# A change to a kernel

A Trainium2 kernel in raw Bass. Each change is traced through the code before it is run; then its result is given, and at the end why.

## The inputs

From the reference program:

~~~python
kernel_name = 'mk_gnn_resnorm_d4_gnn_r16_69f51c'
~~~

The reference program's inputs, by name, type and shape:

~~~text
x: float32 [6250, 128]
src: int32 [206250]
dst: int32 [206250]
edge_attr_16: float32 [206250, 16]
L0_gnn_W: float32 [128, 128]
L0_gnn_edge_w: float32 [16, 128]
L0_gnn_b: float32 [128]
L1_gnn_W_l: float32 [128, 128]
L1_gnn_b_l: float32 [128]
L1_gnn_W_r: float32 [128, 128]
L2_gnn_weight: float32 [128, 128]
L2_gnn_bias: float32 [128]
L3_gnn_gcn_w: float32 [128, 128]
L3_gnn_gcn_b: float32 [128]
L3_gnn_lin_w: float32 [128, 128]
L3_gnn_lin_b: float32 [128]
L3_gnn_gate_w: float32 [128, 128]
L3_gnn_gate_b: float32 [128]
L3_gnn_bn_gamma: float32 [128]
L3_gnn_bn_beta: float32 [128]
~~~

## The kernel

This version passes the check below. Parts that the changes do not touch are left out, as marked.

~~~python
from contextlib import ExitStack
import concourse.bass as bass
from concourse import mybir
F32 = mybir.dt.float32
F16 = mybir.dt.float16
I32 = mybir.dt.int32
ALU = mybir.AluOpType
ACT = mybir.ActivationFunctionType
AX = mybir.AxisListType
N = 6250
E = 206250
D = 128
ED = 16
P = 128
NB = -(-N // P)
NP = NB * P
T8 = 8
SN = 32
NH = 2 * max(-(-E // (2 * T8 * P)), NP // (2 * SN) + 1)
NI = NH // 2
T = NH * T8
WIN = 64
NA = NP // SN
NPR = SN // 2
KW = 2 * NB
GP = 4
GA = NPR // GP
AW = GP * KW
SL = 128
BL = P // NPR
NPB = -(-NP // (2 * P))
QE = 512
QN = T * P // QE
FE = 16
FN = QE // FE
NG = 4
LAG = 4
ET = -(-E // P)
FAR = 16384
YW = NP + WIN
BT = 7
NT = NB // BT
CH = 16
CN = CH * SN
NPAIR = NP // (2 * CN)
TAIL = NP - 2 * NPAIR * CN
SCALE = 1024.0
LAST = N - (NB - 1) * P
NCH = 2 * NPAIR + 1
XT_CUT = NT // 2 + 1
CB = CN // P
TURNS = [(NT + 1 - s) // 2 for s in range(2)]
(W_L0, W_L1, W_R1, W_L2, W_GCN, W_LIN, W_GATE) = range(7)
(B_L0, B_L1, B_L2, B_GCN, B_LIN, B_GATE, BN_GAMMA, BN_BETA) = range(8)
def build(nc, xT_d, x_d, ea_d, src_d, dst_d, next_d, edges_d, firstq_d, first16_d, half_d, w_d, vec_d, out_d):
    ctx = ExitStack()
    with ctx:
        def sb(name, shape, dt=F32):
            return ctx.enter_context(nc.sbuf_tensor(name, shape, dt))
        def sem(name):
            return ctx.enter_context(nc.semaphore(name))
        xw_d = nc.dram_tensor("xw", [NP, D], F32, kind="Internal").ap()
        at_d = nc.dram_tensor("at", [NA, P, NB * SN], F16, kind="Internal").ap()
        x3_d = nc.dram_tensor("x3", [NP, D], F32, kind="Internal").ap()
        deg_d = nc.dram_tensor("node_degrees", [NPB * 2 * P], F32, kind="Internal").ap()
# ... lines 66 to 69 left out
        ident = sb("ident", [P, P])
# ... lines 71 to 74 left out
        BIG = sb("big", [P, 2 * CH * NB * SN], F16)
        big_at = [0]
        def part(shape, dt):
            n = 1
            for s in shape[1:]:
                n *= s
            size = n * (2 if dt == F32 or dt == I32 else 1)
            a = BIG[0:shape[0], big_at[0]:big_at[0] + size]
            big_at[0] += size
            if dt != F16:
                a = a.bitcast(dt)
            if len(shape) == 3:
                a = a.rearrange("p (a b) -> p a b", b=shape[2])
            return a
        gath = part([P, NG * T8, D], F32)
        msg = part([P, 2 * T8, D], F32)
        hot_win = part([P, 2 * T8, WIN], F32)
        assert big_at[0] <= CH * NB * SN
        hot_lo = part([P, 2 * NPR, P], F16)
        hot_key = part([P, 2 * NPR, KW], F16)
        edge_w = part([P, T8, D], F32)
        ea = part([P, NG, P], F32)
        rel = part([P, T], F32)
        half_i = part([P, NH], I32)
        src_i = part([P, T], I32)
        lokeyT = part([P, NPB, 2 * P], F16)
        win_tab = part([1, NH], I32)
        dst_i = part([P, T], I32)
        next_i = part([P, T], I32)
        less = part([P, T], F32)
        assert big_at[0] <= 2 * CH * NB * SN, big_at[0]
        scratch = hot_lo.rearrange("p t f -> p (t f)").bitcast(F32)
        firstq_i = scratch[:, 0:QN].bitcast(I32)
        firstq_f = scratch[:, QN:2 * QN]
        first16_i = hot_key.rearrange("p t f -> p (t f)")[:, 0:2 * NPB * FN].bitcast(I32).rearrange("p (b j) -> p b j", j=FN)
        first16_f = scratch[:, 2 * QN:2 * QN + NPB * FN].rearrange("p (b j) -> p b j", j=FN)
        at = [BIG[:, 0:CH * NB * SN], BIG[:, CH * NB * SN:]]
        yT = sb("yT", [P, YW])
        parts = yT[:, 0:NP].bitcast(F16).rearrange("p (s b f) -> p s b f", s=2, f=D)
        tmp = sb("tmp", [P, 5, BT * D])
        stage = tmp[:, 0:4, :].rearrange("p a b -> p (a b)")[:, 0:NB * SN].bitcast(F16).rearrange("p (h n) -> p h n", h=2)
        flat = tmp[:, :, :].rearrange("p a b -> p (a b)")
        xn = [tmp[:, k, :].rearrange("p (b f) -> p b f", f=D) for k in (0, 1)]
        xs = [tmp[:, k, :].rearrange("p (b f) -> p b f", f=D) for k in (2, 3)]
        xnT = tmp[:, 4, :].rearrange("p (b f) -> p b f", f=D)
        aggT, zpre, zT, gate = ([flat[:, (2 * k + c) * CN:(2 * k + c + 1) * CN] for c in range(2)] for k in range(4))
        bn_row = flat[:, 0:4 * D].rearrange("p (k f) -> p k f", f=D)
        prep = flat[:, 4 * BT * D:4 * BT * D + 7 * P].rearrange("p (k e) -> p k e", e=P)
        hi_i = prep[:, 0, :].bitcast(I32)
        lo_key = prep[:, 1:3, :]
        key_raw, key_up = prep[:, 3, :], prep[:, 3, :]
        unused = prep[:, 4:7, :]
        g_deg = sb("g_deg", [P, 2, NB])
        fast_deg = sb("fast_deg", [P, 2, NB])
# ... lines 129 to 139 left out
        valid = sb("valid", [P, 1])
        pair_dst = sb("pair_dst", [P, NPB])
        pair_key = sb("pair_key", [P, NPB])
        before_q = sb("before_q", [P, NPB])
        before_16 = sb("before_16", [P, NPB])
# ... lines 145 to 154 left out
        rows_d = nc.dram_tensor("rows", [NP, 2 * D], F16, kind="Internal").ap()
# ... lines 156 to 164 left out
        PB = ctx.enter_context(nc.psum_tensor("pb", [P, 8, 512], F32))
        cols = PB[:, 7, 0:P + KW]
        s_in = {n: sem("in_" + n) for n in ("w", "edge_w", "xT0", "xT1", "vecs", "src", "edges", "firsts", "rows", "x")}
        s_const = sem("consts_made")
        s_rowxw, s_rowev = sem("xw_mm"), sem("xw_evac")
# ... lines 170 to 176 left out
        s_tp = sem("slots_turned")
        s_lk = sem("lokeyT_ready")
        s_xb = sem("x_plus_bias")
        s_gath = [sem(f"gathered{h}") for h in range(NG)]
        s_seen = sem("wait_over")
        s_ea = [sem(f"ea_in{h}") for h in range(NG)]
        s_ew = sem("ew_done")
        s_msg = sem("msg_done")
        s_hotw = sem("hot_win_done")
        s_win = sem("win_mm")
        s_add = sem("yT_added")
        s_hot = sem("hot_ready")
        s_amm = sem("a_mm")
        s_aev = sem("a_evac")
        s_sd = sem("sdeg_mm")
        s_ast = [sem(f"a_stored{h}") for h in range(2)]
        s_degst, s_degin = sem("pair_deg_stored"), sem("deg_in")
        s_fin = {n: sem("l0_" + n) for n in ("mm", "add", "stats")}
        def sems(prefix, names):
            return {n: sem(prefix + n) for n in names.split()}
        s_norm = sems("norm_", "sqrt recip ready")
        s_walk = {1: sems("walk1_", "xn0 xn1 xs0 xs1 hi0 hi1 lo tp0 tp1 xnT lin yb0 yb1 y"),
# ... lines 199 to 201 left out
        S = sems("dense_", "at0 at1 main0 main1 evac0 evac1 lin0 lin1 y0 y1 stats0 stats1")
# ... lines 203 to 216 left out
        BN_SRC = {1: x, 2: y, 3: y, 4: y}
        SRC_SCALE = {2: src_l2, 3: src_l3}
        WGT = {1: W_L1, 2: W_L2, 3: W_GCN}
        DST_SCALE = {1: scale_l1, 2: dst_l2, 3: dst_l3}
        ON_SCALE = {1: on_l1, 2: on_l2, 3: on_l3}
        def walk(eng, fn):
            with eng.Fori(0, NT // 2) as p:
                for s in range(2):
                    fn(2 * p + s, s, p)
            if NT % 2:
                fn(NT - 1, 0, NT // 2)
        def walk_ahead(eng, ahead, fn):
            assert NT % 2
            ahead(0, 0, 0)
            with eng.Fori(0, NT // 2) as p:
                ahead(2 * p + 1, 1, p)
                fn(2 * p, 0, p)
                ahead(2 * p + 2, 0, p + 1)
                fn(2 * p + 1, 1, p)
            fn(NT - 1, 0, NT // 2)
        def of(k, c, p):
            return (k - 1) * (NPAIR + 1 - c) + p
        def blocks(a, t):
            return a[:, bass.ds(t * BT, BT), :]
        def chunks(eng, fn):
            with eng.Fori(0, NPAIR) as p:
                fn(p, (0, 1), CB)
            fn(NPAIR, (0,), TAIL // P)
# ... lines 245 to 249 left out
        def off(eng):
            eng.wait_ge(s_off, 11)
            return eng.value_load(off_i[0:1, 0:1], min_val=0, max_val=1)
        def general_sync(sp, k, g_off):
            g = s_g[k]
            before = max(k - 1, 0)
            with sp.If(g_off > 0):
                if k == 0:
                    sp.wait_ge(s_ew, 2 * NH)
                    sp.wait_ge(s_msg, 2 * NH)
                else:
                    sp.wait_ge(s_walk[k]["lo"], NT)
                    for part_of in range(2):
                        sp.dma_start(rows_d[:, part_of * D:part_of * D + D].rearrange("(b p) f -> p b f", p=P), parts_v[part_of]).then_inc(g["table"], 16)
                with sp.Fori(0, NH) as n:
# ... lines 265 to 267 left out
                    if k == 0:
                        sp.dma_start(ea[:, 0, :], ea_d[bass.ds(n, 1), :, :].rearrange("o p n -> (o p) n")).then_inc(g["in"], 16)
                sp.wait_ge(g["done"], before + 1)
        def general_pool(pool, k, g_off):
            g = s_g[k]
            before = max(k - 1, 0)
            with pool.If(g_off > 0):
                if k > 0:
                    pool.wait_ge(g["table"], 32 * (before + 1))
                with pool.Fori(0, NH) as n:
                    pool.wait_ge(g["in"], before * NH * loads(k) + n * loads(k) + loads(k))
                    pool.sem_inc(s_seen, 1)
                    for t in range(T8):
                        nc.gpsimd.indirect_dma_start(g_rows[k][:, t, :], None, rows_d if k > 0 else xw_d,
                                                     bass.IndirectOffsetOnAxis(ap=g_src[:, t:t + 1], axis=0)).then_inc(g[f"gathered{k}"], 16)
        def loads(k):
            return 48 if k == 0 else 32
        def general_pe(pe, k, g_off):
            g = s_g[k]
            before = max(k - 1, 0)
            with pe.If(g_off > 0):
                with pe.Fori(0, NH) as n:
# ... lines 290 to 298 left out
                    with pe.Fori(0, NB) as b:
                        pe.wait_ge(g["hot"], before * NH * NB + n * NB + b + 1)
                        pe.wait_ge(g["sum"], before * NH * NB + n * NB + b)
                        for t in range(T8):
                            ends = {"start": t == 0, "stop": t == T8 - 1}
                            if k == 0:
                                last = nc.tensor.matmul(PB[:, 2, 0:D], g_hot[0][:, t, :], msg[:, t, :], **ends)
                            else:
                                nc.tensor.matmul(PB[:, 2, 0:P], g_rows[k][:, t, 0:D], g_hot[k][:, t, :], start=(t == 0), stop=False)
                                last = nc.tensor.matmul(PB[:, 2, 0:P], g_rows[k][:, t, D:2 * D], g_hot[k][:, t, :], start=False, stop=(t == T8 - 1))
                        if k == 0:
                            for col, hot in ((0, g_hot_src), (1, g_hot[0])):
                                for t in range(T8):
                                    last = nc.tensor.matmul(PB[:, 3, col:col + 1], hot[:, t, :], ones[:, 0:1], start=(t == 0), stop=(t == T8 - 1))
                        last.then_inc(g["mm"], 1)
                if k > 0:
                    with pe.Fori(0, NB) as b:
                        pe.wait_ge(g["block"], before * NB + b + 1)
                        pe.wait_ge(g["lin"], before * NB + b)
                        nc.tensor.matmul(PB[:, 4, 0:D], g_block, wts[:, WGT[k], :], start=True, stop=True).then_inc(g["mm"], 1)
                pe.wait_ge(g["done"], before + 1)
        def general_dve(v, k, g_off):
            g = s_g[k]
            before = max(k - 1, 0)
            with v.If(g_off > 0):
                if k == 0:
                    v.wait_ge(s_win, NH)
                    v.wait_ge(s_amm, GA * NA)
                else:
                    if k != 2:
                        v.wait_ge(s_walk[k]["y"], 2 * NT)
                    if k < 3:
                        for s in range(2):
                            v.wait_ge(s_walk[k][f"yb{s}"], TURNS[s])
# ... lines 333 to 375 left out
        def _(sp):
# ... lines 377 to 387 left out
            for t in range(T8):
                sp.dma_start(edge_w[ED * t:ED * t + ED, t, :], w_d[7, 0:ED, :]).then_inc(s_in["edge_w"], 16)
            for n in range(NG):
                sp.dma_start(ea[:, n, :], ea_d[n]).then_inc(s_ea[n], 16)
            for t in range(NT):
                sp.wait_ge(s_rowev, 2 * t + 2)
                sp.dma_start(xw_d[t * BT * P:(t + 1) * BT * P, :].rearrange("(b p) f -> p b f", p=P),
                             xwS[:, T8 * (t % 2):T8 * (t % 2) + BT, :]).then_inc(s_rowst[t % 2], 16)
            sp.dma_start(next_i, next_d).then_inc(s_in["rows"], 16)
            for n in range(NH):
                if n + NG < NH:
                    sp.wait_ge(s_ew, 2 * n + 2)
                    sp.dma_start(ea[:, n % NG, :], ea_d[n + NG]).then_inc(s_ea[n % NG], 16)
                j = n - LAG
                if 0 <= j < NA:
                    sp.wait_ge(s_aev, GA * (j + 1))
                    sp.dma_start(at_d[j], stage[:, j % 2, :]).then_inc(s_ast[j % 2], 16)
            sp.wait_ge(s_deg["pairs"], 1)
            with nc.allow_non_contiguous_dma(reason="6400 counts, once"):
                sp.dma_start(deg_d.rearrange("(b p a) -> p b a", p=P, a=2), pair_deg[:, :, :]).then_inc(s_degst, 16)
                sp.wait_ge(s_degst, 16)
                sp.dma_start(fast_deg[:, 1, :], deg_d[0:NP].rearrange("(b p) -> p b", p=P)).then_inc(s_degin, 16)
            sp.wait_ge(s_add, NH)
            sp.wait_ge(s_amm, GA * NA)
            sp.wait_ge(s_lk, NPB)
            for h in range(2):
                sp.wait_ge(s_ast[h], 16 * (NA // 2))
            g_off = off(sp)
            general_sync(sp, 0, g_off)
            for k in (1, 2, 3):
                general_sync(sp, k, g_off)
                def load(p, cs, nb):
                    for c in cs:
                        sp.wait_ge(S[f"main{c}"], of(k, c, p))
                        nh = nb * P // SN
                        sp.dma_start(at_d_of(c, nh), at_d[bass.ds(2 * CH * p + CH * c, nh), :, :].rearrange("h p n -> p h n")).then_inc(S[f"at{c}"], 16)
                def at_d_of(c, nh):
                    return at[c].rearrange("p (h n) -> p h n", h=CH)[:, 0:nh, :]
                chunks(sp, load)
            for c in range(2):
# ... lines 428 to 431 left out
            def store(t, s, p):
                sp.wait_ge(Wk[f"xn{s}"], p + 1)
                if p is NT // 2 and s == 0:
                    sp.dma_start(out_d[t * BT * P:(NB - 1) * P, :].rearrange("(b p) f -> p b f", p=P), xn[s][:, 0:BT - 1, :]).then_inc(Wk[f"st{s}"], 16)
                    sp.dma_start(out_d[(NB - 1) * P:N, :], xn[s][0:LAST, BT - 1, :]).then_inc(Wk[f"st{s}"], 16)
                else:
                    sp.dma_start(out_d[bass.ds(t * (BT * P), BT * P), :].rearrange("(b p) f -> p b f", p=P), xn[s]).then_inc(Wk[f"st{s}"], 16)
# ... lines 439 to 442 left out
        def _(pool):
            nc.gpsimd.iota(pair_dst[:, :], [[2 * P, NPB]], base=0, channel_multiplier=2, allow_small_or_imprecise_dtypes=True)
            nc.gpsimd.memset(edge_w[:, :, :], 0.0).then_inc(s_const, 1)
            nc.gpsimd.memset(ident[:, :], 0.0)
            nc.gpsimd.memset(x[:, NB - 1, :], 0.0).then_inc(s_const, 1)
# ... lines 448 to 457 left out
            nc.gpsimd.memset(eps_ln[:, 3:4], 0.0)
            nc.gpsimd.iota(valid[:, :], [[0, 1]], base=0, channel_multiplier=1, allow_small_or_imprecise_dtypes=True).then_inc(s_const, 1)
            for b in range(NPB):
                if b % 5 == 0:
# ... lines 462 to 465 left out
            def slots_in(b):
                nc.gpsimd.indirect_dma_start(slots[:, b, :, :].rearrange("p e k -> p (e k)"), None, edges_d,
                                             bass.IndirectOffsetOnAxis(ap=first_edge[:, b:b + 1], axis=0)).then_inc(s_slot[b % 2], 16)
# ... lines 469 to 476 left out
            for n in range(NH):
                if n >= NG:
                    pool.wait_ge(s_msg, 2 * (n - NG) + 2)
                    pool.sem_inc(s_seen, 1)
                for t in range(n * T8, min(n * T8 + T8, ET)):
                    nc.gpsimd.indirect_dma_start(gath[:, T8 * (n % NG) + t % T8, :], None, xw_d,
                                                 bass.IndirectOffsetOnAxis(ap=src_i[:, t:t + 1], axis=0)).then_inc(s_gath[n % NG], 16)
                if n % BL == BL // 2 and n // BL + 1 < NPB:
                    slots_in(n // BL + 1)
            g_off = off(pool)
            general_pool(pool, 0, g_off)
            for k, bias in ((1, B_L1), (2, B_L2), (3, None)):
                Wk = s_walk[k]
                if k == 1:
                    pool.wait_ge(s_prep, NPB)
                def residual(t, s, p):
                    pool.wait_ge(Wk[f"xn{s}"], p + 1)
                    if k < 3:
                        nc.gpsimd.tensor_tensor(blocks(y, t), xn[s], vecs[:, bias, :].unsqueeze(1).broadcast_to([P, BT, D]), ALU.add).then_inc(Wk[f"yb{s}"], 1)
                    else:
                        pool.dma_start(x3_d[bass.ds(t * (BT * P), BT * P), :].rearrange("(b p) f -> p b f", p=P), xn[s]).then_inc(Wk[f"st{s}"], 16)
# ... lines 498 to 502 left out
        def _(v):
# ... lines 504 to 507 left out
            for b in range(NPB):
                if b >= 4:
                    v.wait_ge(s_cut, b - 3)
                last = nc.vector.tensor_scalar(less[:, b % 4 * QN:b % 4 * QN + QN - 1], firstq_f[:, 1:QN], pair_dst[:, b:b + 1], None, ALU.is_lt, ALU.add, accum_out=before_q[:, b:b + 1]).then_inc(s_cut, 1)
                if b % 5 == 4:
                    v.wait_ge(s_cut, b + 1)
# ... lines 514 to 516 left out
            nc.vector.tensor_tensor(rel[:, :].rearrange("p (n t) -> p n t", t=T8), dst_i.rearrange("p (n t) -> p n t", t=T8),
                                    half_i.unsqueeze(2).broadcast_to([P, NH, T8]), ALU.subtract).then_inc(s_tab, 1)
            v.wait_ge(s_f16, 16 * NPB)
            nc.vector.tensor_tensor(first16_f[:, :, 1:FN], first16_i[:, :, 1:FN], pair_dst[:, :].unsqueeze(2).broadcast_to([P, NPB, FN - 1]), ALU.is_lt).then_inc(s_tab, 1)
            v.wait_ge(s_tab, 3)
            nc.vector.tensor_reduce(out=before_16[:, :], in_=first16_f[:, :, 1:FN], axis=AX.X, op=ALU.add).then_inc(s_tab, 1)
            v.wait_ge(s_tab, 4)
            nc.vector.scalar_tensor_tensor(out=before_16[:, :], in0=before_q[:, :], scalar=float(FN), in1=before_16[:, :], op0=ALU.mult, op1=ALU.add).then_inc(s_cut, 1)
            v.wait_ge(s_cut, NPB + 1)
            nc.vector.tensor_scalar(first_edge[:, :], before_16[:, :], float(2 * FE), None, ALU.mult).then_inc(s_tab, 1)
            v.wait_ge(s_const, 3)
            nc.vector.tensor_copy(ident16[:, :], ident[:, :]).then_inc(s_tab, 1)
            nc.vector.tensor_copy(cols[:, 0:P], cols_pf[:, :])
            nc.vector.tensor_copy(cols[:, P:P + KW], cols_key[:, :]).then_inc(s_tab, 1)
            v.wait_ge(s_tab, 7)
            def window_hot(n):
                at_tile = T8 * (n % 2)
                nc.vector.tensor_tensor(hot_win[:, at_tile:at_tile + T8, :], cols[:, 0:WIN].unsqueeze(1).broadcast_to([P, T8, WIN]),
                                        rel[:, n * T8:n * T8 + T8].unsqueeze(2).broadcast_to([P, T8, WIN]), ALU.is_equal).then_inc(s_hotw, 1)
            cuts = [NPB + 1]
            def cut_step(instruction):
                instruction.then_inc(s_cut, 1)
                cuts[0] += 1
            def split_slots(b):
                src_v, dst_v = slots[:, b, :, 0], slots[:, b, :, 1]
                v.wait_ge(s_slot[b % 2], 16 * (b // 2 + 1))
                cut_step(nc.vector.tensor_scalar(hi_i, src_v, 7, None, ALU.logical_shift_right))
                v.wait_ge(s_cut, cuts[0])
                if b > 0:
                    v.wait_ge(s_tp, b)
                nc.vector.scalar_tensor_tensor(out=lo_key[:, 0, :], in0=hi_i, scalar=float(-P), in1=src_v, op0=ALU.mult, op1=ALU.add)
                cut_step(nc.vector.scalar_tensor_tensor(out=key_raw, in0=dst_v, scalar=float(NB), in1=hi_i, op0=ALU.mult, op1=ALU.add))
                v.wait_ge(s_cut, cuts[0])
                cut_step(nc.vector.tensor_scalar(key_up, key_raw, pair_key[:, b:b + 1], -1.0, ALU.subtract, ALU.max))
                v.wait_ge(s_cut, cuts[0])
                nc.vector.tensor_scalar(lo_key[:, 1, :], key_up, float(KW), None, ALU.min).then_inc(s_prep, 1)
                for k, limit in enumerate((0, NB, KW)):
                    last = nc.vector.tensor_scalar(unused[:, k, :], key_up, float(limit), None, ALU.is_lt, ALU.add, accum_out=below[:, b, k:k + 1])
                cut_step(last)
                v.wait_ge(s_cut, cuts[0])
            def hots(j):
                b, c = j // BL, j % BL * NPR
                if j >= 2:
                    v.wait_ge(s_amm, GA * (j - 1))
                v.wait_ge(s_lk, b + 1)
                at_pair = NPR * (j % 2)
                nc.vector.tensor_tensor(hot_lo[:, at_pair:at_pair + NPR, :], cols[:, 0:P].unsqueeze(1).broadcast_to([P, NPR, P]),
                                        lokeyT[:, b, c:c + NPR].unsqueeze(2).broadcast_to([P, NPR, P]), ALU.is_equal)
                nc.vector.tensor_tensor(hot_key[:, at_pair:at_pair + NPR, :], cols[:, P:P + KW].unsqueeze(1).broadcast_to([P, NPR, KW]),
                                        lokeyT[:, b, P + c:P + c + NPR].unsqueeze(2).broadcast_to([P, NPR, KW]), ALU.is_equal).then_inc(s_hot, 1)
            def window_add(n):
                win_at = v.value_load(win_tab[0:1, n:n + 1], min_val=0, max_val=NP)
                v.wait_ge(s_win, n + 1)
                if n > 0:
                    v.wait_ge(s_add, n)
                where = yT[:, bass.ds(win_at, WIN)]
                nc.vector.tensor_tensor(where, where, PB[:, 2 + n % 2, 0:WIN], ALU.add).then_inc(s_add, 1)
            window_hot(0)
            for n in range(NH):
                if n % BL == 2 and n // BL < NPB:
                    split_slots(n // BL)
                if 0 <= n - LAG < NA:
                    hots(n - LAG)
                if n > 0:
                    window_add(n - 1)
                for q in range(2):
                    v.wait_ge(s_ew, 2 * n + q + 1)
                    if q == 0:
                        v.wait_ge(s_gath[n % NG], 16 * T8 * (n // NG) + 16 * min(T8, ET - n * T8))
                    nc.vector.tensor_tensor(msg[:, T8 * (n % 2) + 4 * q:T8 * (n % 2) + 4 * q + 4, :], PB[:, q, :].rearrange("p (t f) -> p t f", f=D),
                                            gath[:, T8 * (n % NG) + 4 * q:T8 * (n % NG) + 4 * q + 4, :], ALU.mult).then_inc(s_msg, 1)
                if n + 1 < NH:
                    window_hot(n + 1)
                if n == 6:
                    v.wait_ge(s_in["rows"], 16)
                    nc.vector.tensor_tensor(less, next_i, dst_i, ALU.is_lt).then_inc(s_off, 1)
                elif n == 7:
                    v.wait_ge(s_off, 1)
                    nc.vector.tensor_scalar(less, less, 0.0, None, ALU.is_gt, ALU.add, accum_out=flags[:, 1:2]).then_inc(s_off, 1)
                elif n == 8:
                    v.wait_ge(s_off, 2)
                    nc.vector.scalar_tensor_tensor(out=less, in0=dst_i, scalar=float(N), in1=rel[:, 0:T], op0=ALU.is_lt, op1=ALU.mult).then_inc(s_off, 1)
                elif n == 9:
                    v.wait_ge(s_off, 3)
                    nc.vector.tensor_scalar(less, less, float(WIN), None, ALU.is_ge, ALU.add, accum_out=flags[:, 0:1]).then_inc(s_off, 1)
                elif 16 <= n < 16 + NT:
                    if n == 16:
# ... lines 604 to 606 left out
                    nc.vector.tensor_tensor(blocks(x, t), blocks(x, t), vecs[:, B_L0, :].unsqueeze(1).broadcast_to([P, BT, D]), ALU.add).then_inc(s_xb, 1)
                elif n == BL * (NPB - 1) + 4:
                    nc.vector.tensor_tensor(pair_deg[:, :, :], below[:, :, 1:3], below[:, :, 0:2], ALU.subtract).then_inc(s_deg["pairs"], 1)
                    nc.vector.tensor_scalar(unused[:, 0, 0:NPB], below[:, :, 2], float(P), None, ALU.is_ge, ALU.add, accum_out=flags[:, 2:3]).then_inc(s_off, 1)
            window_add(NH - 1)
            v.wait_ge(s_off, 6)
            nc.vector.tensor_reduce(out=off_f[:, :], in_=PB[:, 7, 0:3], axis=AX.X, op=ALU.add).then_inc(s_off, 1)
            v.wait_ge(s_off, 7)
            nc.vector.tensor_scalar(off_f[:, :], off_f[:, :], 1.0, None, ALU.min).then_inc(s_off, 1)
            v.wait_ge(s_off, 8)
            nc.vector.tensor_copy(off_i[:, :], off_f[:, :]).then_inc(s_off, 1)
            nc.vector.tensor_scalar(on_f[:, :], off_f[:, :], -1.0, 1.0, ALU.mult, ALU.add).then_inc(s_off, 1)
            v.wait_ge(s_sd, NA)
            nc.vector.tensor_reduce(out=fast_deg[:, 0, :], in_=PB[:, 6, 0:NB * T8].rearrange("p (h d) -> p h d", d=T8), axis=AX.X, op=ALU.add).then_inc(s_off, 1)
            v.wait_ge(s_off, 11)
            v.wait_ge(s_add, NH)
            F = s_fin
            def finish(t, s, p):
                v.wait_ge(F["mm"], t + 1)
# ... lines 626 to 645 left out
            def norm(k):
                v.wait_ge(s_norm["sqrt"], k)
                nc.vector.reciprocal(rstd[:, :], rstd[:, :]).then_inc(s_norm["recip"], 1)
                v.wait_ge(s_norm["recip"], k)
                nc.vector.scalar_tensor_tensor(out=shift[:, :], in0=mean_var[:, :, 0], scalar=-1.0, in1=rstd[:, :], op0=ALU.mult, op1=ALU.mult).then_inc(s_norm["ready"], 1)
# ... lines 651 to 653 left out
                def scaled(t, s, p):
                    v.wait_ge(Wk[f"xn{s}"], p + 1)
                    v.wait_ge(Wk[f"hi{s}"], p)
                    if not (isinstance(t, int) and t == 0):
                        v.wait_ge(Wk["lo"], t - 1)
                    if k == 1:
                        nc.vector.tensor_scalar(xs[s], xn[s], SCALE, None, ALU.mult).then_inc(Wk[f"xs{s}"], 1)
                    else:
                        nc.vector.tensor_tensor(xs[s], xn[s], SRC_SCALE[k][:, bass.ds(t * BT, BT)].unsqueeze(2).broadcast_to([P, BT, D]), ALU.mult).then_inc(Wk[f"xs{s}"], 1)
# ... lines 663 to 760 left out
            def bn(instruction):
                instruction.then_inc(s_bn, 1)
                step[0] += 1
# ... lines 764 to 796 left out
            norm(4)
        @block.tensor
        def _(pe):
            pe.wait_ge(s_in["w"], 32)
            for t in range(NT):
                if t in (0, XT_CUT):
                    pe.wait_ge(s_in[f"xT{int(t > 0)}"], 16)
                for b in range(BT):
                    if b % 4 == 0 and t >= 2:
                        pe.wait_ge(s_rowev, 2 * (t - 2) + b // 4 + 1)
                    last = nc.tensor.matmul(PB[:, 2 * (t % 2) + b // 4, b % 4 * P:b % 4 * P + P], xT[:, (t * BT + b) * P:(t * BT + b + 1) * P], wts[:, W_L0, :], start=True, stop=True)
                    if b in (3, BT - 1):
                        last.then_inc(s_rowxw, 1)
            pe.wait_ge(s_in["edge_w"], 16 * T8)
            def edge_products(n):
                pe.wait_ge(s_ea[n % NG], 16 * (n // NG + 1))
                for q in range(2):
                    nc.tensor.matmul(PB[:, q, :], ea[:, n % NG, :], edge_w[:, 4 * q:4 * q + 4, :], start=True, stop=True).then_inc(s_ew, 1)
            def turn_slots(b):
                pe.wait_ge(s_prep, b + 1)
                pe.wait_ge(s_add, b * BL + 1)
                for k in range(2):
                    last = nc.tensor.transpose(PB[:, 2, WIN + k * P:WIN + k * P + P], lo_key[:, k, :], ident[:, :])
                last.then_inc(s_tp, 1)
            def a_products(j):
                pe.wait_ge(s_hot, j + 1)
                for g in range(GA * j, GA * j + GA):
                    if g >= 2:
                        pe.wait_ge(s_aev, g - 1)
                    for i in range(GP):
                        at_pair = NPR * (j % 2) + g % GA * GP + i
                        last = nc.tensor.matmul(PB[:, 4 + g % 2, i * KW:i * KW + KW], hot_lo[:, at_pair, :], hot_key[:, at_pair, :], start=True, stop=True)
                    last.then_inc(s_amm, 1)
            def out_degrees(j):
                pe.wait_ge(s_aev, GA * j + GA)
                for g in range(GA):
                    last = nc.tensor.matmul(PB[:, 6, 0:NB * T8], ident16[:, :], stage[:, j % 2, :].rearrange("p (h d) -> p h d", d=SN)[:, :, g * T8:g * T8 + T8],
                                            start=(j == 0 and g == 0), stop=(j == NA - 1 and g == GA - 1))
                last.then_inc(s_sd, 1)
            pe.wait_ge(s_rowev, 2 * NT)
            pe.wait_ge(s_tab, 6)
            edge_products(0)
            for n in range(NH):
                if n % BL == 2 and n // BL < NPB:
                    turn_slots(n // BL)
                if 0 <= n - LAG < NA:
                    a_products(n - LAG)
                pe.wait_ge(s_msg, 2 * n + 2)
                pe.wait_ge(s_hotw, n + 1)
                if n >= 2:
                    pe.wait_ge(s_add, n - 1)
                if n % BL == 2 and n // BL < NPB:
                    pe.wait_ge(s_lk, n // BL + 1)
                for t in range(T8):
                    last = nc.tensor.matmul(PB[:, 2 + n % 2, 0:WIN], msg[:, T8 * (n % 2) + t, :], hot_win[:, T8 * (n % 2) + t, :], start=(t == 0), stop=(t == T8 - 1))
                last.then_inc(s_win, 1)
                if n + 1 < NH:
                    edge_products(n + 1)
                if 0 <= n - LAG - 1 < NA:
                    out_degrees(n - LAG - 1)
            pe.wait_ge(s_off, 5)
            pe.wait_ge(s_hotw, NH)
            pe.wait_ge(s_hot, NA)
            nc.tensor.matmul(PB[:, 7, 0:3], ones[:, :], flags[:, :], start=True, stop=True).then_inc(s_off, 1)
            pe.wait_ge(s_add, NH)
            g_off = off(pe)
            general_pe(pe, 0, g_off)
            for t in range(NT):
                if t >= 2:
                    pe.wait_ge(s_fin["add"], 2 * t - 2)
                for b in range(BT):
                    last = nc.tensor.transpose(PB[:, 2 * (t % 2) + b // 4, b % 4 * P:b % 4 * P + P], yT[:, (t * BT + b) * P:(t * BT + b + 1) * P], ident[:, :])
                last.then_inc(s_fin["mm"], 1)
            for k in (1, 2, 3):
                Wk = s_walk[k]
                def turned(t, s, p):
                    pe.wait_ge(Wk[f"xn{s}"], p + 1)
                    if not (isinstance(t, int) and t == 0):
                        pe.wait_ge(Wk["xnT"], t - 1)
                    for b in range(BT):
                        last = nc.tensor.transpose(PB[:, 2 - 2 * s + b // 4, b % 4 * P:b % 4 * P + P], xn[s][:, b, :], ident[:, :])
                    last.then_inc(Wk[f"tp{s}"], 1)
                def linear(t, s, p):
                    pe.wait_ge(Wk["xnT"], t + 1)
                    pe.wait_ge(Wk["y"], 2 * t)
                    for b in range(BT):
                        for bank, w in ((4, W_R1),) if k == 1 else ((4, W_LIN), (6, W_GCN)):
                            last = nc.tensor.matmul(PB[:, bank + b // 4, b % 4 * P:b % 4 * P + P], xnT[:, b, :], wts[:, w, :], start=True, stop=True)
                    last.then_inc(Wk["lin"], 1)
# ... lines 886 to 914 left out
                def turned_z(p, cs, nb):
                    for c in cs:
                        pe.wait_ge(s_gated[f"z{c}"], p + 1)
                        pe.wait_ge(s_gated[f"zts{c}"], p)
                        for b in range(nb):
                            last = nc.tensor.transpose(PB[:, 2 + c, b * P:b * P + P], zpre[c][:, b * P:b * P + P], ident[:, :])
                        last.then_inc(s_gated[f"zt{c}"], 1)
                def gate_products(p, cs, nb):
                    for c in cs:
                        pe.wait_ge(s_gated[f"g{c}"], p)
                        pe.wait_ge(s_gated[f"zts{c}"], p + 1)
                        for b in range(nb):
                            last = nc.tensor.matmul(PB[:, 6 + c, b * P:b * P + P], zT[c][:, b * P:b * P + P], wts[:, W_GATE, :], start=True, stop=True)
                        last.then_inc(s_gated[f"gate{c}"], 1)
# ... lines 929 to 937 left out
            pe.wait_ge(s_bn, 3)
            nc.tensor.matmul(PB[:, 0, 0:D], ones[:, :], bn_row[:, 0, :], start=True, stop=True).then_inc(s_bn_pe, 1)
            pe.wait_ge(s_bn, 7)
            nc.tensor.matmul(PB[:, 1, 0:D], ones[:, :], bn_row[:, 2, :], start=True, stop=True).then_inc(s_bn_pe, 1)
        @block.scalar
        def _(act):
            for t in range(NT):
                for q, nb in ((0, 4), (1, BT - 4)):
                    act.wait_ge(s_rowxw, 2 * t + q + 1)
                    if t >= 2 and q == 0:
                        act.wait_ge(s_rowst[t % 2], 16 * (t // 2))
                    nc.scalar.copy(xwS[:, T8 * (t % 2) + 4 * q:T8 * (t % 2) + 4 * q + nb, :], PB[:, 2 * (t % 2) + q, 0:nb * P].rearrange("p (b n) -> p b n", n=P)).then_inc(s_rowev, 1)
            act.wait_ge(s_const, 2)
            act.dma_start(x[:, 0:NB - 1, :], x_d[0:(NB - 1) * P, :].rearrange("(b p) f -> p b f", p=P)).then_inc(s_in["x"], 16)
            act.dma_start(x[0:LAST, NB - 1, :], x_d[(NB - 1) * P:N, :]).then_inc(s_in["x"], 16)
            act.dma_start(vecs[:, :, :], vec_d.broadcast_to([P, 8, D])).then_inc(s_in["vecs"], 16)
            def evict(j):
                if j >= 2:
                    act.wait_ge(s_ast[j % 2], 16 * (j // 2))
                    act.wait_ge(s_sd, j - 1)
                for g in range(GA * j, GA * j + GA):
                    act.wait_ge(s_amm, g + 1)
                    c = g % GA * 2 * GP
                    nc.scalar.copy(stage[:, j % 2, :].rearrange("p (h d) -> p h d", d=SN)[:, :, c:c + 2 * GP].rearrange("p h (i a) -> p h i a", a=2),
                                   PB[:, 4 + g % 2, 0:AW].rearrange("p (i h a) -> p h i a", i=GP, a=2)).then_inc(s_aev, 1)
            for n in range(NH):
                if n % BL == 2 and n // BL < NPB:
                    act.wait_ge(s_tp, n // BL + 1)
                    nc.scalar.copy(lokeyT[:, n // BL, :], PB[:, 2, WIN:WIN + 2 * P]).then_inc(s_lk, 1)
                if 0 <= n - LAG < NA:
                    evict(n - LAG)
            act.wait_ge(s_add, NH)
            act.wait_ge(s_sd, NA)
            for h in range(2):
                act.wait_ge(s_ast[h], 16 * (NA // 2))
            def norm(k):
                if k == 1:
                    act.wait_ge(s_fin["stats"], 3 * NT)
                elif k == 4:
                    act.wait_ge(s_bn, 11 + NT + 1)
                else:
                    for c in range(2):
                        act.wait_ge(S[f"stats{c}"], 3 * of(k, c, 0))
                nc.scalar.activation(rstd[:, :], mean_var[:, :, 1], ACT.Sqrt, bias=eps_ln[:, 1:2]).then_inc(s_norm["sqrt"], 1)
            def rows(k, t, s, p):
                Wk = s_walk[k]
                for n in {1: ("tp", "xs", "yb"), 2: ("xs", "yb"), 3: ("tp", "xs"), 4: ()}[k]:
                    act.wait_ge(Wk[f"{n}{s}"], p)
                if k >= 3:
                    act.wait_ge(Wk[f"st{s}"], 16 * p)
                for b in range(BT):
                    last = nc.scalar.activation(xn[s][:, b, :], BN_SRC[k][:, bass.ds(t * BT + b, 1), :].rearrange("p o f -> p (o f)"), ACT.Identity,
                                                scale=rstd[:, bass.ds(t * BT + b, 1)], bias=shift[:, bass.ds(t * BT + b, 1)])
                last.then_inc(Wk[f"xn{s}"], 1)
            for k in (1, 2, 3):
# ... lines 993 to 995 left out
                def high_part(t, s, p):
                    act.wait_ge(Wk[f"xs{s}"], p + 1)
                    nc.scalar.copy(blocks(parts_v[0], t), xs[s]).then_inc(Wk[f"hi{s}"], 1)
                walk_ahead(act, lambda t, s, p: rows(k, t, s, p), high_part)
                act.wait_ge(Wk["lo"], NT)
# ... lines 1001 to 1009 left out
                def dense(p, cs, nb):
                    n = nb * P
                    for c in cs:
                        act.wait_ge(S[f"main{c}"], of(k, c, p + 1))
                        act.wait_ge(S[f"lin{c}"], of(k, c, p))
                        nc.scalar.copy(aggT[c][:, 0:n], PB[:, c, 0:n]).then_inc(S[f"evac{c}"], 1)
                    if k == 3:
                        for c in cs:
                            act.wait_ge(S[f"y{c}"], of(k, c, p + 1))
                            nc.scalar.activation(zpre[c][:, 0:n], zpre[c][:, 0:n], ACT.Tanh).then_inc(s_gated[f"z{c}"], 1)
                        for c in cs:
                            act.wait_ge(s_gated[f"zt{c}"], p + 1)
                            act.wait_ge(s_gated[f"gate{c}"], p)
                            nc.scalar.copy(zT[c][:, 0:n], PB[:, 2 + c, 0:n]).then_inc(s_gated[f"zts{c}"], 1)
                        for c in cs:
                            act.wait_ge(s_gated[f"gate{c}"], p + 1)
# ... lines 1026 to 1048 left out
    ea = np.zeros((NH * T8 * P, ED), np.float32)
# ... lines 1050 to 1075 left out
def kernel(**inputs):
    import concourse.bacc as bacc
    from concourse.bass_utils import run_bass_kernel_spmd
    arrays = layout(inputs)
    nc = bacc.Bacc("TRN2", target_bir_lowering=False, num_devices=1)
    ins = [nc.dram_tensor(n, a.shape, mybir.dt.from_np(a.dtype), kind="ExternalInput").ap() for n, a in arrays.items()]
    out = nc.dram_tensor("out", (N, D), F32, kind="ExternalOutput").ap()
    build(nc, *ins, out)
    r = run_bass_kernel_spmd(nc, [arrays], core_ids=[0])
    return r.results[0]["out"]
~~~

## The check

Each version is built for the chip and then run in the instruction-level simulator with its race detector on. The run must end, and the outputs must be finite and agree with the reference within bounds. A version can fail by a data race, a semaphore race, a deadlock, NaN or inf, wrong values, a read of memory that it has not written, or a refusal by the build. The simulator fills memory that was never written with NaN and refuses most reads of bytes that still belong to an earlier tile.

## Change 1, to the kernel above

~~~diff
--- before.py
+++ after.py
@@ -34,7 +34,8 @@
 FE = 16
 FN = QE // FE
 NG = 4
-LAG = 4
+LAG = 5
+HS = 3
 ET = -(-E // P)
 FAR = 16384
 YW = NP + WIN
@@ -90,8 +91,8 @@
         msg = part([P, 2 * T8, D], F32)
         hot_win = part([P, 2 * T8, WIN], F32)
         assert big_at[0] <= CH * NB * SN
-        hot_lo = part([P, 2 * NPR, P], F16)
-        hot_key = part([P, 2 * NPR, KW], F16)
+        hot_lo = part([P, HS * NPR, P], F16)
+        hot_key = part([P, HS * NPR, KW], F16)
         edge_w = part([P, T8, D], F32)
         ea = part([P, NG, P], F32)
         rel = part([P, T], F32)
@@ -100,8 +101,7 @@
         lokeyT = part([P, NPB, 2 * P], F16)
         win_tab = part([1, NH], I32)
         dst_i = part([P, T], I32)
-        next_i = part([P, T], I32)
-        less = part([P, T], F32)
+        next_i = lokeyT.rearrange("p b e -> p (b e)")[:, 2 * NPB * P - 2 * T:].bitcast(I32)
         assert big_at[0] <= 2 * CH * NB * SN, big_at[0]
         scratch = hot_lo.rearrange("p t f -> p (t f)").bitcast(F32)
         firstq_i = scratch[:, 0:QN].bitcast(I32)
@@ -119,6 +119,7 @@
         xnT = tmp[:, 4, :].rearrange("p (b f) -> p b f", f=D)
         aggT, zpre, zT, gate = ([flat[:, (2 * k + c) * CN:(2 * k + c + 1) * CN] for c in range(2)] for k in range(4))
         bn_row = flat[:, 0:4 * D].rearrange("p (k f) -> p k f", f=D)
+        less = flat[:, NB * SN:NB * SN + T]
         prep = flat[:, 4 * BT * D:4 * BT * D + 7 * P].rearrange("p (k e) -> p k e", e=P)
         hi_i = prep[:, 0, :].bitcast(I32)
         lo_key = prep[:, 1:3, :]
@@ -180,15 +181,14 @@
         s_gath = [sem(f"gathered{h}") for h in range(NG)]
         s_seen = sem("wait_over")
         s_ea = [sem(f"ea_in{h}") for h in range(NG)]
-        s_ew = sem("ew_done")
+        s_pe = sem("window_and_next_ew_done")
         s_msg = sem("msg_done")
         s_hotw = sem("hot_win_done")
-        s_win = sem("win_mm")
         s_add = sem("yT_added")
         s_hot = sem("hot_ready")
         s_amm = sem("a_mm")
         s_aev = sem("a_evac")
-        s_sd = sem("sdeg_mm")
+        s_sd = sem("sdeg_summed")
         s_ast = [sem(f"a_stored{h}") for h in range(2)]
         s_degst, s_degin = sem("pair_deg_stored"), sem("deg_in")
         s_fin = {n: sem("l0_" + n) for n in ("mm", "add", "stats")}
@@ -255,7 +255,7 @@
             before = max(k - 1, 0)
             with sp.If(g_off > 0):
                 if k == 0:
-                    sp.wait_ge(s_ew, 2 * NH)
+                    sp.wait_ge(s_pe, NH + 1)
                     sp.wait_ge(s_msg, 2 * NH)
                 else:
                     sp.wait_ge(s_walk[k]["lo"], NT)
@@ -322,8 +322,8 @@
             before = max(k - 1, 0)
             with v.If(g_off > 0):
                 if k == 0:
-                    v.wait_ge(s_win, NH)
-                    v.wait_ge(s_amm, GA * NA)
+                    v.wait_ge(s_pe, NH + 1)
+                    v.wait_ge(s_amm, 2 * NA)
                 else:
                     if k != 2:
                         v.wait_ge(s_walk[k]["y"], 2 * NT)
@@ -396,11 +396,11 @@
             sp.dma_start(next_i, next_d).then_inc(s_in["rows"], 16)
             for n in range(NH):
                 if n + NG < NH:
-                    sp.wait_ge(s_ew, 2 * n + 2)
+                    sp.wait_ge(s_pe, n + 1)
                     sp.dma_start(ea[:, n % NG, :], ea_d[n + NG]).then_inc(s_ea[n % NG], 16)
                 j = n - LAG
                 if 0 <= j < NA:
-                    sp.wait_ge(s_aev, GA * (j + 1))
+                    sp.wait_ge(s_aev, 2 * (j + 1))
                     sp.dma_start(at_d[j], stage[:, j % 2, :]).then_inc(s_ast[j % 2], 16)
             sp.wait_ge(s_deg["pairs"], 1)
             with nc.allow_non_contiguous_dma(reason="6400 counts, once"):
@@ -408,7 +408,7 @@
                 sp.wait_ge(s_degst, 16)
                 sp.dma_start(fast_deg[:, 1, :], deg_d[0:NP].rearrange("(b p) -> p b", p=P)).then_inc(s_degin, 16)
             sp.wait_ge(s_add, NH)
-            sp.wait_ge(s_amm, GA * NA)
+            sp.wait_ge(s_amm, 2 * NA)
             sp.wait_ge(s_lk, NPB)
             for h in range(2):
                 sp.wait_ge(s_ast[h], 16 * (NA // 2))
@@ -556,37 +556,36 @@
                 v.wait_ge(s_cut, cuts[0])
             def hots(j):
                 b, c = j // BL, j % BL * NPR
-                if j >= 2:
-                    v.wait_ge(s_amm, GA * (j - 1))
+                if j >= HS:
+                    v.wait_ge(s_amm, 2 * (j - HS + 1))
                 v.wait_ge(s_lk, b + 1)
-                at_pair = NPR * (j % 2)
+                at_pair = NPR * (j % HS)
                 nc.vector.tensor_tensor(hot_lo[:, at_pair:at_pair + NPR, :], cols[:, 0:P].unsqueeze(1).broadcast_to([P, NPR, P]),
                                         lokeyT[:, b, c:c + NPR].unsqueeze(2).broadcast_to([P, NPR, P]), ALU.is_equal)
                 nc.vector.tensor_tensor(hot_key[:, at_pair:at_pair + NPR, :], cols[:, P:P + KW].unsqueeze(1).broadcast_to([P, NPR, KW]),
                                         lokeyT[:, b, P + c:P + c + NPR].unsqueeze(2).broadcast_to([P, NPR, KW]), ALU.is_equal).then_inc(s_hot, 1)
             def window_add(n):
                 win_at = v.value_load(win_tab[0:1, n:n + 1], min_val=0, max_val=NP)
-                v.wait_ge(s_win, n + 1)
+                v.wait_ge(s_pe, n + 2)
                 if n > 0:
                     v.wait_ge(s_add, n)
                 where = yT[:, bass.ds(win_at, WIN)]
                 nc.vector.tensor_tensor(where, where, PB[:, 2 + n % 2, 0:WIN], ALU.add).then_inc(s_add, 1)
             window_hot(0)
             for n in range(NH):
-                if n % BL == 2 and n // BL < NPB:
-                    split_slots(n // BL)
-                if 0 <= n - LAG < NA:
-                    hots(n - LAG)
-                if n > 0:
-                    window_add(n - 1)
+                v.wait_ge(s_pe, n + 1)
+                v.wait_ge(s_gath[n % NG], 16 * T8 * (n // NG) + 16 * min(T8, ET - n * T8))
                 for q in range(2):
-                    v.wait_ge(s_ew, 2 * n + q + 1)
-                    if q == 0:
-                        v.wait_ge(s_gath[n % NG], 16 * T8 * (n // NG) + 16 * min(T8, ET - n * T8))
                     nc.vector.tensor_tensor(msg[:, T8 * (n % 2) + 4 * q:T8 * (n % 2) + 4 * q + 4, :], PB[:, q, :].rearrange("p (t f) -> p t f", f=D),
                                             gath[:, T8 * (n % NG) + 4 * q:T8 * (n % NG) + 4 * q + 4, :], ALU.mult).then_inc(s_msg, 1)
                 if n + 1 < NH:
                     window_hot(n + 1)
+                if n > 0:
+                    window_add(n - 1)
+                if n % BL == 2 and n // BL < NPB:
+                    split_slots(n // BL)
+                if 0 <= n + 1 - LAG < NA:
+                    hots(n + 1 - LAG)
                 if n == 6:
                     v.wait_ge(s_in["rows"], 16)
                     nc.vector.tensor_tensor(less, next_i, dst_i, ALU.is_lt).then_inc(s_off, 1)
@@ -616,7 +615,7 @@
             v.wait_ge(s_off, 8)
             nc.vector.tensor_copy(off_i[:, :], off_f[:, :]).then_inc(s_off, 1)
             nc.vector.tensor_scalar(on_f[:, :], off_f[:, :], -1.0, 1.0, ALU.mult, ALU.add).then_inc(s_off, 1)
-            v.wait_ge(s_sd, NA)
+            v.wait_ge(s_sd, 1)
             nc.vector.tensor_reduce(out=fast_deg[:, 0, :], in_=PB[:, 6, 0:NB * T8].rearrange("p (h d) -> p h d", d=T8), axis=AX.X, op=ALU.add).then_inc(s_off, 1)
             v.wait_ge(s_off, 11)
             v.wait_ge(s_add, NH)
@@ -811,49 +810,55 @@
             def edge_products(n):
                 pe.wait_ge(s_ea[n % NG], 16 * (n // NG + 1))
                 for q in range(2):
-                    nc.tensor.matmul(PB[:, q, :], ea[:, n % NG, :], edge_w[:, 4 * q:4 * q + 4, :], start=True, stop=True).then_inc(s_ew, 1)
+                    last = nc.tensor.matmul(PB[:, q, :], ea[4 * ED * q:4 * ED * q + 4 * ED, n % NG, :],
+                                            edge_w[4 * ED * q:4 * ED * q + 4 * ED, 4 * q:4 * q + 4, :], start=True, stop=True)
+                return last
             def turn_slots(b):
                 pe.wait_ge(s_prep, b + 1)
-                pe.wait_ge(s_add, b * BL + 1)
+                pe.wait_ge(s_add, b * BL + 2)
                 for k in range(2):
-                    last = nc.tensor.transpose(PB[:, 2, WIN + k * P:WIN + k * P + P], lo_key[:, k, :], ident[:, :])
+                    last = nc.tensor.transpose(PB[:, 3, WIN + k * P:WIN + k * P + P], lo_key[:, k, :], ident[:, :])
                 last.then_inc(s_tp, 1)
-            def a_products(j):
-                pe.wait_ge(s_hot, j + 1)
-                for g in range(GA * j, GA * j + GA):
-                    if g >= 2:
-                        pe.wait_ge(s_aev, g - 1)
+            def a_products(j, half):
+                if half == 0:
+                    pe.wait_ge(s_hot, j + 1)
+                if 2 * j + half > 0:
+                    pe.wait_ge(s_aev, 2 * j + half)
+                for g in (0, 1):
                     for i in range(GP):
-                        at_pair = NPR * (j % 2) + g % GA * GP + i
-                        last = nc.tensor.matmul(PB[:, 4 + g % 2, i * KW:i * KW + KW], hot_lo[:, at_pair, :], hot_key[:, at_pair, :], start=True, stop=True)
-                    last.then_inc(s_amm, 1)
+                        at_pair = NPR * (j % HS) + 2 * GP * half + GP * g + i
+                        last = nc.tensor.matmul(PB[:, 4 + g, i * KW:i * KW + KW], hot_lo[:, at_pair, :], hot_key[:, at_pair, :], start=True, stop=True)
+                last.then_inc(s_amm, 1)
             def out_degrees(j):
-                pe.wait_ge(s_aev, GA * j + GA)
+                pe.wait_ge(s_aev, 2 * j + 2)
                 for g in range(GA):
                     last = nc.tensor.matmul(PB[:, 6, 0:NB * T8], ident16[:, :], stage[:, j % 2, :].rearrange("p (h d) -> p h d", d=SN)[:, :, g * T8:g * T8 + T8],
                                             start=(j == 0 and g == 0), stop=(j == NA - 1 and g == GA - 1))
-                last.then_inc(s_sd, 1)
+                if j == NA - 1:
+                    last.then_inc(s_sd, 1)
             pe.wait_ge(s_rowev, 2 * NT)
             pe.wait_ge(s_tab, 6)
-            edge_products(0)
+            edge_products(0).then_inc(s_pe, 1)
             for n in range(NH):
-                if n % BL == 2 and n // BL < NPB:
-                    turn_slots(n // BL)
                 if 0 <= n - LAG < NA:
-                    a_products(n - LAG)
+                    a_products(n - LAG, 0)
                 pe.wait_ge(s_msg, 2 * n + 2)
+                if n + 1 < NH:
+                    edge_products(n + 1)
                 pe.wait_ge(s_hotw, n + 1)
                 if n >= 2:
                     pe.wait_ge(s_add, n - 1)
-                if n % BL == 2 and n // BL < NPB:
+                if n % BL == 3 and n // BL < NPB:
                     pe.wait_ge(s_lk, n // BL + 1)
                 for t in range(T8):
                     last = nc.tensor.matmul(PB[:, 2 + n % 2, 0:WIN], msg[:, T8 * (n % 2) + t, :], hot_win[:, T8 * (n % 2) + t, :], start=(t == 0), stop=(t == T8 - 1))
-                last.then_inc(s_win, 1)
-                if n + 1 < NH:
-                    edge_products(n + 1)
+                last.then_inc(s_pe, 1)
+                if 0 <= n - LAG < NA:
+                    a_products(n - LAG, 1)
                 if 0 <= n - LAG - 1 < NA:
                     out_degrees(n - LAG - 1)
+                if n % BL == 2 and n // BL < NPB:
+                    turn_slots(n // BL)
             pe.wait_ge(s_off, 5)
             pe.wait_ge(s_hotw, NH)
             pe.wait_ge(s_hot, NA)
@@ -954,20 +959,19 @@
             def evict(j):
                 if j >= 2:
                     act.wait_ge(s_ast[j % 2], 16 * (j // 2))
-                    act.wait_ge(s_sd, j - 1)
-                for g in range(GA * j, GA * j + GA):
-                    act.wait_ge(s_amm, g + 1)
-                    c = g % GA * 2 * GP
-                    nc.scalar.copy(stage[:, j % 2, :].rearrange("p (h d) -> p h d", d=SN)[:, :, c:c + 2 * GP].rearrange("p h (i a) -> p h i a", a=2),
-                                   PB[:, 4 + g % 2, 0:AW].rearrange("p (i h a) -> p h i a", i=GP, a=2)).then_inc(s_aev, 1)
+                for half in range(2):
+                    act.wait_ge(s_amm, 2 * j + half + 1)
+                    c = half * 4 * GP
+                    nc.scalar.copy(stage[:, j % 2, :].rearrange("p (h d) -> p h d", d=SN)[:, :, c:c + 4 * GP].rearrange("p h (k i a) -> p h k i a", k=2, a=2),
+                                   PB[:, 4:6, 0:AW].rearrange("p k (i h a) -> p h k i a", i=GP, a=2)).then_inc(s_aev, 1)
             for n in range(NH):
+                if 0 <= n - LAG < NA:
+                    evict(n - LAG)
                 if n % BL == 2 and n // BL < NPB:
                     act.wait_ge(s_tp, n // BL + 1)
-                    nc.scalar.copy(lokeyT[:, n // BL, :], PB[:, 2, WIN:WIN + 2 * P]).then_inc(s_lk, 1)
-                if 0 <= n - LAG < NA:
-                    evict(n - LAG)
+                    nc.scalar.copy(lokeyT[:, n // BL, :], PB[:, 3, WIN:WIN + 2 * P]).then_inc(s_lk, 1)
             act.wait_ge(s_add, NH)
-            act.wait_ge(s_sd, NA)
+            act.wait_ge(s_sd, 1)
             for h in range(2):
                 act.wait_ge(s_ast[h], 16 * (NA // 2))
             def norm(k):
~~~

### Trace

1. The diff, in order.
 - `LAG` 4→5, new `HS = 3`; `hot_lo`/`hot_key` grow to three slots.
 - `next_i` moves onto the tail of `lokeyT`; `less` moves onto `flat[:, NB*SN:NB*SN+T]`.
 - `s_ew` and `s_win` merge into `s_pe`; `s_sd` counts once.
 - General-path, SP and final waits are rescaled (`s_pe`, `s_amm`, `s_aev`).
 - DVE: `hots` uses `j % HS` and runs one trip earlier relative to `LAG`; msg products come first, then `window_hot`, `window_add`, `split_slots`, `hots`.
 - PE: `edge_products` uses 64 partitions per q; slot transposes go to bank 3; `a_products` goes in halves over banks 4 and 5; order changes.
 - ACT: `evict` makes two copies over `PB[:, 4:6]`; the `s_sd` wait per j is dropped; `evict` precedes the `lokeyT` copy, which reads bank 3.

2. Constants: NB=49, NP=6272, NH=202, T=1616, NA=196, NPR=16, KW=98, NPB=25, QN=404. With LAG=5, `a_products` and `evict` run at n=5..200, and `out_degrees` at n=6..201, ending at j=195. `hots(n-4)` runs at n=4..199. Nothing falls off the loop's end.

3. Does `BIG` hold it? In f16 columns: gath 8192, msg 4096, hot_win 2048 = 14336. Then hot_lo 6144 → 20480, hot_key 4704 → 25184, edge_w 2048 → 27232, ea 1024 → 28256, rel 3232 → 31488, half_i 404 → 31892, src_i 3232 → 35124, lokeyT 6400 → 41524, win_tab 404 → 41928, dst_i 3232 → 45160. The limit is 50176 and the first assert's is 25088. Both asserts hold.

4. Is `next_i` overwritten before its read? It takes lokeyT columns 3168..6399, first touched by block 12, copied at ACT n=98. DVE reads `next_i` at n=6, after `v.wait_ge(s_in["rows"], 16)`, and waits for that read with `s_off` 1 at n=7. Block 12's copy needs `s_tp` 13, hence `s_prep` 13 from DVE far later. Ordered. No earlier `hots` reads those columns.

5. Is `less` clear of its neighbours? It is flat columns 1568..3183; stage ends at 1568 and prep begins at 3584. The first users write up to 3·404+403=1615 columns, inside. Its last use is n=9, before any xn or aggT work. Whether a left-out alias of `tmp` lives in those columns during setup cannot be seen.

6. The scratch views: firstq and first16 need 808+800=1608 fp32 of hot_lo's 3072, and first16_i 1600 of hot_key's 4704 columns. DVE waited through `s_tab` before any `hots`.

7. `s_pe` values: `edge_products(0)` gives 1; PE trip n gives n+2, and covers window n and edges n+1. The Trainium skill's tensor-engine page says matmuls start and complete in program order, so the last increment covers edges issued before the window.
 - SP reloads `ea[n % NG]` after `s_pe` n+1: edges n are done.
 - DVE trip n waits n+1: edges n and window n-1 are done, so msg and hot_win slots are free (msg slot n%2 was last read by window n-2; `window_hot(n+1)` rewrites window n-1's slot).
 - `window_add(n)` waits n+2: window n is done. At n=201 that is 203, the total. General waits of NH+1=203 agree.

8. Edge products overwriting banks 0 and 1: PE waits `s_msg` 2n+2 before `edge_products(n+1)`, so both DVE reads are over. The values: `edge_w[16t:16t+16, t]` is the only nonzero part, so q=0 needs partitions 0..63 and q=1 needs 64..127, exactly the slices. Start partitions 0 and 64 are legal row tiles, and they write different banks, so the row-tile rule for one bank is met.

9. Bank 3 at slot turning. Trip 8b+2 runs window in bank 2. `turn_slots` waits `s_add` 8b+2, meaning window_add(8b+1), the last reader of bank 3, is done. ACT copies after `s_tp`. The next bank-3 window is trip 8b+3, guarded by `s_lk` b+1. DVE's next bank-3 read follows that window. For b=0: add(1) makes 2. For b=24: n=194, window 195 waits `s_lk` 25. No two engines meet there.

10. Does the new order deadlock? DVE trip n needs only PE trip n-1. At trip 8b+2 it adds window n-1, then splits slots with `s_tp` b, eight trips old. PE's window n needs msg and hotw of DVE trips n and n-1, then `turn_slots` needs `s_prep` b+1, given in the same DVE trip without PE trip n. ACT at n=8b+2 first evicts j=n-5, which needs half 1, issued by PE before `turn_slots`; then it makes the lokeyT copy. PE trip 8b+3 starts with half 0 of the next j, needing the prior evict, already ahead of the copy. No cycle.

11. `hots`: j at DVE trip j+4, product at PE trip j+5. Reuse waits `s_amm` 2(j-2), both halves of j-3. For j=3 that is 2; for j=195, 386. PE issued those at trip j+2. `s_lk` for j=8b falls at DVE trip 8b+4, after `s_pe` required trip 8b+3, itself behind `s_lk` b+1. Closed.

12. Banks 4 and 5: half h of j waits `s_aev` 2j+h, all earlier copies. ACT waits `s_amm` 2j+h+1. For j=0: amm 1, aev 1, amm 2, aev 2. No read meets a write. Columns: pair 8h+4k+i lands at 16h+8k+2i+a, the same as the old 2·pair+a.

13. The dropped `act.wait_ge(s_sd, j - 1)`: can evict(j) overwrite stage while out_degrees(j-2) reads? That matmul is at PE trip j+4; evict(j) waits for `a_products(j, 0)` of trip j+5. In-order matmul completion closes it. The DMA store of j-2 is still awaited by `s_ast`. SP waits `s_aev` 2(j+1), both copies. At its trip n SP blocks only on PE trip n, while edges for n+1 were requested at SP trip n-3, so no loop forms.

14. Final waits: `s_sd` 1 comes from j=195 alone, at PE trip 201, after which DVE reads bank 6. SP loads `at` over hot_lo and hot_key after `s_amm` 392, `s_add` 202 and `s_lk` 25, then `off` waits for DVE's last flags. Hot_key now straddles both halves of `at`, but the waits cover all of it before either load.

15. Is the new ACT copy legal? Its PSUM source is h stride 2, k stride 512, i stride 98, a stride 1: four free dims that do not merge; the output's k, i, a do merge. The skill's SBUF page describes an operand as step/num pairs in a 4-D tensor layout, with the partition counted apart, which fits four free dims. Whether ACTIVATE carries the 4-D or a 3-D form the Trainium skill does not say; the old copy used three. This stays an open risk. Reading two banks at once is allowed on trn2 by the advanced page.

16. Weighing: ordering, counts, indices and space all close. The riskiest changed access is ACT overwriting `stage` without its `s_sd` wait, closed by `pe.wait_ge(s_hot, j + 1)`-led `a_products(j, 0)` being queued after `out_degrees(j-2)` and `act.wait_ge(s_amm, 2 * j + half + 1)`. The residue is a possible build refusal of the four-dim copy. The forecast is a pass.

Verdict before the run: it passes the check (chance of passing: 77 in 100).

### Result

The version passed the check. It also gave the right result on a Trainium2 chip.

## Why change 1 passed

A near version failed with a data race:

~~~text
PsumBankConflict: PSUM bank conflict (core 0): PE WRITE(pb) and the earlier PE WRITE(pb) both use PSUM bank 0, partitions 0-31, and nothing orders them: the earlier instruction is PE instruction #50 and engine PE is only synchronized with PE instructions through #49. PSUM collision: two Tensor Engine matmuls from different row tiles (stationary operands at SBUF partitions 0 and 32, tiling mode 32x128) write the same PSUM bank quadrant (partitions 0-127 and 0-127) without ordering. The PE array runs different row tiles of one tiling mode concurrently; on trn2 this is NRT error 1004 (PSUM_COLLISION) at 4 or more fp32 columns per matmul and silently wrong sums at 1-2 columns.
[cut]
~~~

From that version to this one:

~~~diff
--- before.py
+++ after.py
@@ -810,7 +810,7 @@
             def edge_products(n):
                 pe.wait_ge(s_ea[n % NG], 16 * (n // NG + 1))
-                for g in (0, 2, 1, 3):
-                    last = nc.tensor.matmul(PB[:, g // 2, g % 2 * 2 * D:g % 2 * 2 * D + 2 * D], ea[2 * ED * g:2 * ED * g + 2 * ED, n % NG, :],
-                                            edge_w[2 * ED * g:2 * ED * g + 2 * ED, 2 * g:2 * g + 2, :], start=True, stop=True)
+                for q in range(2):
+                    last = nc.tensor.matmul(PB[:, q, :], ea[4 * ED * q:4 * ED * q + 4 * ED, n % NG, :],
+                                            edge_w[4 * ED * q:4 * ED * q + 4 * ED, 4 * q:4 * q + 4, :], start=True, stop=True)
                 return last
             def turn_slots(b):
~~~

The tightest place is `edge_products`. It now uses only part of the contraction rows, so its matmuls sit in different row tiles of the PE array. The writing `matmul(PB[:, q, :], ea[4 * ED * q:4 * ED * q + 4 * ED, n % NG, :], ...)` gives stationary partitions 0-63 bank 0 and 64-127 bank 1. The two tiles therefore never share a bank. `pe.wait_ge(s_msg, 2 * n + 2)` keeps the next trip from overwriting either bank before DVE has read it.

The near version used four tiles of 32 partitions, with g = 0, 2, 1, 3 writing `PB[:, g // 2, ...]`. Tiles 0 and 1, at partitions 0 and 32, both wrote bank 0, in disjoint columns and with no wait between them. That matches the message's bank 0 and start partitions 0 and 32. Issuing tile 2 between them did not order them.

The rule is in the message and in the Trainium skill's PSUM page: two row tiles of one tiling mode may not write one bank quadrant concurrently, and disjoint columns do not help. In-order starting and completion of matmuls is not enough.

The sums stay right because `edge_w` is zeroed and filled only at `edge_w[ED * t:ED * t + ED, t, :]`. Slots 0-3 thus need only rows 0-63, and slots 4-7 only rows 64-127.

The trace in hindsight. Step 8 decided it: start partitions 0 and 64 "write different banks", and the nonzero `edge_w` rows are exactly the slices. Recounting NH=202, NA=196, 45160 of 50176 columns, `s_pe` 203, `s_amm` 392 and the trips of `hots`, `evict` and `out_degrees` agrees with the code. Step 16 names the `stage` overwrite as the riskiest access. It is closed as stated, but the near version broke at the row tiles of step 8. The result settles step 15's doubt: the four-free-dimension ScalarE copy over banks 4 and 5 builds and gives right values on the chip. Step 5 left the unprinted aliases of `tmp` open, and the run shows no harm from them.

To carry over. When a matmul is cut into slices of contraction partitions, list each slice's row tile and output bank. Different row tiles of one tiling mode writing one bank quadrant need a real ordering between them or separate banks, even for disjoint columns.
